# A change to a kernel

A Trainium2 kernel in raw Bass. Each change is traced through the code before it is run; then its result is given, and at the end why.

## The inputs

The reference program's inputs, by name, type and shape:

~~~text
L0_attn_x: float32 [8, 256, 128]
L0_attn_w_kv_down: float32 [128, 128]
L0_attn_w_kv_up: float32 [128, 2048]
L0_attn_w_q: float32 [128, 1024]
L0_attn_w_out: float32 [1024, 128]
L0_ffn_Wqkv: float32 [6, 128, 3072]
L0_ffn_q_scale: float32 [6, 64]
L0_ffn_k_scale: float32 [6, 64]
L0_ffn_Wo: float32 [6, 1024, 128]
L0_ffn_ln_g: float32 [6, 128]
L0_ffn_ln_b: float32 [6, 128]
L0_ffn_W1: float32 [6, 128, 682]
L0_ffn_b1: float32 [6, 682]
L0_ffn_W2: float32 [6, 341, 128]
L0_ffn_b2: float32 [6, 128]
~~~

## The kernel

This version passes the check below. Parts that the changes do not touch are left out, as marked.

~~~python
import itertools
from contextlib import ExitStack
import numpy as np
import concourse.bass as bass
from concourse import mybir
F32 = mybir.dt.float32
BF16 = mybir.dt.bfloat16
F32R = mybir.dt.float32r
ALU = mybir.AluOpType
ACT = mybir.ActivationFunctionType
AX_X = mybir.AxisListType.X
ds = bass.ds
P = 128
NB, T = 8, 256
TT = T // P
DEPTH = 6
H, D = 16, 64
G, HG = 4, 4
HD = H * D
GW = HG * D
STEPS = NB * G
WIN = 32
LN_EXP = "natural_log_exp_and_others"
INNER = P * 4 * 2 // 3
CW = [P, P, INNER - 2 * P]
PAIRS = NB // 2
N_SMALL = 4 * HG + 6 + 3
QK_SCALE = 8.0
NBIG = -1e30
LNS = 2.0 ** 30
ROOT = 2.0 ** 15
EPS = 1e-5
SPANS = [(0, P), (0, 2 * P)]
PT_COLS = 3 * P
KEYS = 2 * WIN
TILES = P // WIN
UNITS = DEPTH * NB
GROUPS = UNITS * G
LAYER = NB * G
MLPS = UNITS // 2
FIRST = -4
def block_of(slot, x):
    return 4 * (slot // 2) + slot % 2 + 2 * x
PT_ON_DVE, PT_ON_ACT = (1, 3), (0, 2)
Q1, Q2, K1, K2, LG, LB, B2, BA, BG, NPAR = 0, 1, 2, 3, 4, 5, 6, 7, 10, 13
CONST = {}
# ... lines 47 to 51 left out
NCONST = _at
def constants():
    c = np.zeros((P, NCONST), np.float32)
    def put(name, a):
        at, n = CONST[name]
        c[:, at:at + n] = a
# ... lines 58 to 64 left out
    for x in range(2):
        r, q = np.arange(KEYS)[None, :], i % WIN
        first = block_of(0, x) == 0
        ok = (r >= q) & (r <= q + WIN) & ((r >= WIN) | (i >= WIN) | (not first))
        parts.append(np.where(ok, 0.0, NBIG))
    put("mask_local", np.concatenate(parts * 2, 1))
    put("blk", i // 32 == np.arange(P)[None, :] // 32)
    put("avg", np.full((P, P), 1.0 / P))
    put("center", np.eye(P) - 1.0 / P)
    half = np.arange(0, D, 2, dtype=np.float32)
    inv = (1.0 / np.float32(10000.0) ** (half / np.float32(D))).astype(np.float32)
    pos = np.arange(T, dtype=np.float32)
    freqs = (pos[None, :] * inv[:, None]).astype(np.float32).astype(np.float64)
    base = ((half + np.float32(0.4 * D)) / np.float32(1.4 * D)).astype(np.float64)
    scale = base[:, None] ** ((pos[None, :] - T // 2) / (WIN // 2)).astype(np.float64)
    cos, sin = np.cos(freqs), np.sin(freqs)
    rot = np.concatenate([cos * scale * (QK_SCALE * ROOT), sin * scale * (QK_SCALE * ROOT), cos / scale * ROOT, sin / scale * ROOT], 1)
    put("rot", np.tile(rot, (HG, 1)))
    return c
def build(nc, x, w_kv_down, w_kv_up, w_q, w_out, Wqkv, q_scale, k_scale, Wo, ln_g, ln_b, W1, b1, W2, b2, const, out):
    with ExitStack() as ctx:
        def sb(name, shape, dt=F32):
            return ctx.enter_context(nc.sbuf_tensor(name, shape, dt))
        def sem(name):
            return ctx.enter_context(nc.semaphore(name))
        consts = sb("consts", [P, NCONST])
        def con(name):
            at, n = CONST[name]
            return consts[:, at:at + n]
# ... lines 94 to 116 left out
        tabs = sb("tabs", [P, 4, 2, T])
# ... lines 118 to 145 left out
        def ln_n(m):
            return late_ln if m >= G else gate[:, 0:2, 0:T]
        def rinv(m):
            return late_rinv if m >= G else gate[:, 0:2, T:2 * T]
        pair_bank = ctx.enter_context(nc.psum_tensor("pair_bank", [P, 2, 512], F32))
        bank = [pair_bank[:, 0, :], pair_bank[:, 1, :]] + [ctx.enter_context(nc.psum_tensor(f"bank{i}", [P, 512], F32)) for i in range(2, 8)]
        B_T, B_M, B_X = bank[2], bank[3], bank[6]
        both = pair_bank[:, :, 0:4 * KEYS].rearrange("p a (k r) -> p a k r", r=KEYS)
        B_S, B_Q, B_K, B_Y, B_N = bank[:4], bank[4], bank[5], bank[6], bank[7]
# ... lines 155 to 159 left out
        names += """spread_zero w_in split_high split_done rot_par_ready q_tabs_ready k_tabs_ready gain_ready gate_bias_ready out_bias_ready
            x_high_ready x_split lk_done lq_done lv_done k_prod q_prod k_square q_square sums_ready k_summed q_summed
            n_done ln_done rinv_ready bound_ready zn_ready z_in0 z_in1 z_in2 z_in3 lv_ready v_late_in0 v_late_in1 v_late_in2 v_late_in3
            scores_done top_ready shifted raised sum_ready part_ready weights_ready turned spread_ready lpv_done lyt_ready
            wo_in0 wo_in1 wo_in2 wo_in3 lwo_done lres_done xc_done xc_ready xc_squared var_done ln_var rstd_ready xh_raw xh_ready
            w1_gate_in w1_up_in w2_in gate_done gate_ready gelu_done up_done hid_ready mlp_done mlp_res""".split()
        S = {n: sem(n) for n in names}
        def after(eng, name, value):
            if not (isinstance(value, int) and value <= 0):
                eng.wait_ge(S[name], value)
        def late_pair(g, has):
            return "s2" in has if g else "post" in has
        def first_batch(step, ph):
            for g in range(G):
                step(ph, -1, ("s1",), g, 1)
        def middle(eng, step, ph):
            for g in range(G):
                step(ph, 0, ("s1", "s2"), g, 0)
            with eng.Fori(0, NB // 2 - 1) as r:
                for odd in (1, 0):
                    for g in range(G):
                        step(ph, 2 * r + 2 - odd, ("s1", "s2", "post"), g, odd)
        def last_batch(step, ph, slot):
            for g in range(G):
                step(ph, NB - 1, ("s2", "post"), g, 1)
                slot(g - G)
        def turn(step, ph, has):
            step(ph, NB, has, 0, 0)
        def stream(slot):
            for s in range(GROUPS):
                slot(s)
        def active(s, first, last):
            return first <= s < last
        def mlp_slot(s, first):
            return s % (2 * G) == first % (2 * G) and first <= s < first + 2 * G * MLPS
        def layer_begun(s, at):
            l, k = divmod(s - at, LAYER)
            return l + 1 if k == 0 and 0 <= l < DEPTH - 1 else 0
        W, N, L = UNITS - 1, GROUPS - 1, MLPS - 1
        UP_BANKS, GATE_BANKS, ROW_BANKS = (0, 1, 4), (3, 2, 5), (5, 7, 7, 0)
        block = ctx.enter_context(nc.Block())
        @block.sync
        def _(sp):
# ... lines 203 to 209 left out
            def gate_weights(l):
                sp.dma_start(w1[:, INNER:2 * INNER], W1[ds(l, 1), :, INNER:2 * INNER].rearrange("a p n -> (a p) n")).then_inc(S["w1_gate_in"], 16)
            def up_weights(l):
                sp.dma_start(w1[:, 0:INNER], W1[ds(l, 1), :, 0:INNER].rearrange("a p n -> (a p) n")).then_inc(S["w1_up_in"], 16)
            def down_weights(l):
                row = W2[ds(l, 1), :, :].rearrange("a p n -> (a p) n")
                sp.dma_start(w2[:, 0:2, :], row[0:2 * P, :].rearrange("(c p) n -> p c n", p=P)).then_inc(S["w2_in"], 16)
                sp.dma_start(w2[0:CW[2], 2, :], row[2 * P:INNER, :]).then_inc(S["w2_in"], 16)
            def qkv_weights(l):
                row = Wqkv[ds(l, 1), :, :].rearrange("a p n -> (a p) n")
                for j in range(3):
                    sp.dma_start(w_qkv[:, j, :], row[:, j * HD:(j + 1) * HD]).then_inc(S["w_in"], 16)
            def out_weights(l, g):
                row = Wo[ds(l, 1), :, :].rearrange("a (c p) n -> p (a c) n", p=P)
                sp.dma_start(wo[:, 2 * g:2 * g + 2, :], row[:, 2 * g:2 * g + 2, :]).then_inc(S[f"wo_in{g}"], 16)
# ... lines 225 to 228 left out
            def small(dst, src):
                nonlocal n_small
                sp.dma_start(dst, src).then_inc(S["small_in"], 16)
                n_small += 1
            def param_rows(j):
                return par_rows[j * DEPTH:(j + 1) * DEPTH]
# ... lines 235 to 248 left out
            def slot(s):
                if active(s, -2, GROUPS - 2):
                    g = (s + 2) % G
                    sp.wait_ge(S["zn_ready"], s + 3)
                    if s + 2 < G:
                        sp.wait_ge(S["qk_done"], HG * (STEPS - G + s + 3))
                    for h in range(HG):
                        for half in range(2):
                            to = 64 * (h % 2) + 32 * half
                            sp.dma_start(zqk[to:to + 32, g, :, h // 2, :], z_norm[32 * h:32 * h + 32, s % 2, :, half, :]).then_inc(S[f"z_in{g}"], 16)
                if active(s, -3, GROUPS - 3):
                    g, odd = (s + 3) % G, (s + 3) // G % 2
                    cols = slice(g * GW, (g + 1) * GW)
                    sp.wait_ge(S["lv_ready"], s + 4)
                    sp.dma_start(v_late[WIN:P, odd, :, cols], v_sb[0:P - WIN, odd, :, cols]).then_inc(S[f"v_late_in{g}"], 16)
                    sp.dma_start(v_late[0:WIN, odd, 1, cols], v_sb[P - WIN:P, odd, 0, cols]).then_inc(S[f"v_late_in{g}"], 16)
                if 0 <= s < G:
                    if s == 0:
                        sp.wait_ge(S["wo_done"], NB + 1)
                    out_weights(0, s)
                l = layer_begun(s, LAYER - 14)
                if l:
                    sp.wait_ge(S["split_done"], G * l)
                    qkv_weights(l)
                for g in range(G):
                    l = layer_begun(s, LAYER - 1 + g)
                    if l:
                        sp.wait_ge(S["lwo_done"], s - 1)
                        out_weights(l, g)
                l = layer_begun(s, LAYER + 8)
                if l:
                    sp.wait_ge(S["gate_done"], 3 * PAIRS * l)
                    gate_weights(l)
                l = layer_begun(s, LAYER + 13)
                if l:
                    sp.wait_ge(S["up_done"], 3 * PAIRS * l)
                    up_weights(l)
                l = layer_begun(s, LAYER + 14)
                if l:
                    sp.wait_ge(S["mlp_done"], PAIRS * l)
                    down_weights(l)
# ... lines 290 to 300 left out
        def _(pool):
# ... lines 302 to 309 left out
            def split_weights(src, g, high, count, done):
                cols = slice(g * GW, (g + 1) * GW)
                pool.tensor_copy(w_high[:, :, cols], src[:, :, cols]).then_inc(S[high], 1)
                pool.wait_ge(S[high], count)
                pool.tensor_tensor(w_low[:, :, cols], src[:, :, cols], w_high[:, :, cols].bitcast(F32), ALU.subtract).then_inc(S[done], 1)
            def normalise(m, idx):
                parity = m % 2
                return pool.tensor_tensor(z_norm[:, parity, idx, :, :], rinv(m)[:, idx, :].unsqueeze(1).broadcast_to([P, 2, T]), z_raw[:, parity, idx, :, :], ALU.mult)
            def rotated(m, parity, idx, prod, mark):
                pool.wait_ge(S[prod], m + 1)
                after(pool, "zn_ready", m - 1)
                for half in range(2):
                    a = pool.tensor_tensor(z_raw[:, parity, idx, half, :], rot_u[:, idx, half, :], rot_v[:, idx, 1 - half, :], ALU.add)
                a.then_inc(S[mark], 1)
            def slot(s):
                one, two = active(s, -4, GROUPS - 4), active(s, -3, GROUPS - 3)
                if s == 0:
                    pool.wait_ge(S["pv_done"], STEPS)
                    pool.memset(spread[:, :, :, :], 0.0).then_inc(S["spread_zero"], 1)
                if one:
                    rotated(s + 4, s % 2, 1, "k_prod", "k_summed")
                if two:
                    pool.wait_ge(S["bound_ready"], s + 4)
                    after(pool, f"z_in{(s + 1) % G}", 16 * 2 * HG * ((s + 1) // G + 1))
                    pool.wait_ge(S["k_summed"], s + 4)
                    normalise(s + 3, 1)
                if one:
                    pool.wait_ge(S["k_square"], s + 5)
                    pool.wait_ge(S["q_square"], s + 5)
                    after(pool, "n_done", s + 4)
                    pool.tensor_tensor(sqs[:, :, :], sq[:, :, 0, :], sq[:, :, 1, :], ALU.add).then_inc(S["sums_ready"], 1)
                if two:
                    pool.wait_ge(S["q_summed"], s + 4)
                    normalise(s + 3, 0).then_inc(S["zn_ready"], 1)
                if one:
                    rotated(s + 4, s % 2, 0, "q_prod", "q_summed")
                for g in range(G):
                    l = layer_begun(s, LAYER - 7 + g)
                    if l:
                        pool.wait_ge(S["w_in"], 16 * 3 * (l + 1))
                        pool.wait_ge(S["lv_done"], s + 4)
                        split_weights(w_qkv, g, "split_high", G * l + g + 1, "split_done")
            def split_causal(i):
                pool.wait_ge(S["xt_ready"], i // 2 + 1)
                after(pool, "q_done", G * i)
                pool.tensor_copy(x_high[:, 0, :], attn[:, i, :]).then_inc(S["cq_high"], 1)
                pool.wait_ge(S["cq_high"], i + 1)
                pool.tensor_tensor(x_low[:, 0, :], attn[:, i, :], x_high[:, 0, :].bitcast(F32), ALU.subtract).then_inc(S["cq_split"], 1)
                pool.wait_ge(S["latent_ready"], i // 2 + 1)
                after(pool, "v_done", G * i)
                pool.tensor_copy(x_high[:, 1, :], xh[:, i, :]).then_inc(S["ck_high"], 1)
                pool.wait_ge(S["ck_high"], i + 1)
                pool.tensor_tensor(x_low[:, 1, :], xh[:, i, :], x_high[:, 1, :].bitcast(F32), ALU.subtract).then_inc(S["ck_split"], 1)
# ... lines 363 to 377 left out
        def _(act):
# ... lines 379 to 391 left out
            def exps(n, pair):
                for h in (2 * pair, 2 * pair + 1):
                    act.wait_ge(S["nm_ready"], HG * n + h + 1)
                    at = 0
                    for t, (k0, w) in enumerate(SPANS):
                        a = act.activation(probs[:, h, t * P + k0:t * P + k0 + w], B_S[h][:, at:at + w], ACT.Exp,
                                           bias=nm[:, h, t:t + 1], accum_out=rsum[:, h, t:t + 1])
                        at += w
                    a.then_inc(S["exp_done"], 1)
            def pt_out(n, pair):
                for h in PT_ON_ACT:
                    if h // 2 == pair:
                        act.wait_ge(S["pt_done"], HG * n + h + 1)
                        after(act, "pv_done", n)
                        act.activation(probs_t[:, h, 0:PT_COLS], B_S[h][:, 0:PT_COLS], ACT.Copy).then_inc(S["pt_act"], 1)
            def values_out(m):
                og, odd = m % G, m // G % 2
                act.wait_ge(S["lv_done"], m + 1)
                after(act, "lpv_done", m - 2 * G + 1)
                if m < 2 * G:
                    act.wait_ge(S["pv_done"], STEPS - G if m < G else STEPS)
                act.activation(v_sb[:, odd, :, og * GW:(og + 1) * GW], B_N[:, :].rearrange("p (t n) -> p t n", t=TT), ACT.Copy).then_inc(S["lv_ready"], 1)
            def causal(ph, b, has, g, odd):
                i = b
                s1, s2 = ("s1" in has), ("s2" in has)
                n, n1 = i * G + g, (i + 1) * G + g
                if s2 and not s1 and g:
                    values_out(g - 1)
                if s1 if g else s2:
                    m, og, oo = n1 - 1, (g - 1) % G, (1 - odd) if g else odd
# ... lines 422 to 441 left out
            def gains(l):
                act.activation(gain[:, :], pars[:, LG:LG + 2, ds(l, 1)].rearrange("p n a -> p (n a)"), ACT.Copy).then_inc(S["gain_ready"], 1)
                act.wait_ge(S["gain_ready"], l + 1)
            def gate_biases(l):
                act.activation(gate_bias[:, :], pars[:, BG:BG + 3, ds(l, 1)].rearrange("p n a -> p (n a)"), ACT.Copy).then_inc(S["gate_bias_ready"], 1)
                act.wait_ge(S["gate_bias_ready"], l + 1)
            def rotary_scales(l):
                act.activation(par_rot[:, 0:LG], pars[:, 0:LG, ds(l, 1)].rearrange("p n a -> p (n a)"), ACT.Copy)
                act.activation(par_rot[:, LG:LG + 2], pars[:, Q2:LG:2, ds(l, 1)].rearrange("p n a -> p (n a)"), ACT.Copy, scale=-1.0).then_inc(S["rot_par_ready"], 1)
            def rotary_tables(l, idx):
                act.wait_ge(S["rot_par_ready"], l + 1)
                for part, c2 in enumerate((2 * idx + 1, LG + idx)):
                    j = 2 * idx + part
                    for half, c in enumerate((2 * idx, c2)):
                        m = act.activation(tabs[:, j, half, :], con("rot")[:, j * T:(j + 1) * T], ACT.Copy, scale=par_rot[:, c:c + 1])
                m.then_inc(S[("q_tabs_ready", "k_tabs_ready")[idx]], 1)
            def squares(m, done, src, idx, mark):
                act.wait_ge(S[done], m + 1)
                after(act, "sums_ready", m)
                act.activation(sq[:, idx, :, :], src[:, :].rearrange("p (a t) -> p a t", a=2), ACT.Square).then_inc(S[mark], 1)
            def spread_out(n):
                act.wait_ge(S["turned"], n + 1)
                after(act, "lpv_done", n)
                tiles = B_T.rearrange("p (h s c) -> p h s c", h=HG, s=TILES)
                for x in range(2):
                    rows = slice(KEYS * x, KEYS * x + KEYS)
                    a = act.activation(spread[rows, :, :, WIN * x:WIN * x + WIN], tiles[rows, :, :, :], ACT.Copy)
                a.then_inc(S["spread_ready"], 1)
            def deviations(w, src):
                act.wait_ge(S["var_done"], w + 1)
                act.activation(ln_v[:, :], src[:, 0:T], ACT.Ln, bias=tiny[:, 1:2]).then_inc(S["ln_var"], 1)
                act.wait_ge(S["ln_var"], w + 1)
                after(act, "xh_raw", w)
                act.activation(rstd[:, :], ln_v[:, :], ACT.Exp, scale=-0.5).then_inc(S["rstd_ready"], 1)
            def gained(w):
                act.wait_ge(S["xh_raw"], w + 1)
                act.activation(xh[:, w % NB, :], xc[:, :], ACT.Identity, bias=gain[:, 1:2], scale=gain[:, 0:1]).then_inc(S["xh_ready"], 1)
            def xc_squares(w):
                act.wait_ge(S["xc_ready"], w + 1)
                after(act, "var_done", w)
                act.activation(xc2[:, :], xc[:, :], ACT.Square).then_inc(S["xc_squared"], 1)
            def output_out(n):
                og = n % G
                act.wait_ge(S["lpv_done"], n + 1)
                after(act, "lwo_done", n + 1 - G)
                act.activation(yt[:, 2 * og:2 * og + 2, :], B_T.rearrange("p (c t) -> p c t", c=2), ACT.Copy).then_inc(S["lyt_ready"], 1)
            def gelus(p):
                act.preload_act_table(ACT.Gelu)
                act.wait_ge(S["gate_ready"], 3 * p + 3)
                act.activation(gate[:, 0:2, :], gate[:, 0:2, :], ACT.Gelu).then_inc(S["gelu_done"], 1)
            def last_gelus(p):
                act.activation(gate[0:CW[2], 2, :], gate[0:CW[2], 2, :], ACT.Gelu).then_inc(S["gelu_done"], 1)
            def slot(s):
                g = s % G
                one, two = active(s, -4, GROUPS - 4), active(s, -3, GROUPS - 3)
                three, four = active(s, 0, GROUPS), active(s, 1, GROUPS + 1)
                normed = g == 0 and active(s, 2 * G, 2 * G + GROUPS)
                if two and s >= 0:
                    values_out(s + 3)
                if s == 1:
                    act.wait_ge(S["spread_zero"], 2)
                if four:
                    spread_out(s - 1)
                if mlp_slot(s, 17):
                    act.preload_act_table_set(LN_EXP)
                if normed:
                    deviations((s - 8) // G, B_M)
                if three:
                    act.wait_ge(S["shifted"], s + 1)
                    act.activation(both, both, ACT.Exp).then_inc(S["raised"], 1)
                if two:
                    m = s + 3
                    act.wait_ge(S["n_done"], m + 1)
                    act.activation(ln_n(m), B_N[:, :].rearrange("p (a t) -> p a t", a=2), ACT.Ln, bias=tiny[:, 0:1], scale=LNS).then_inc(S["ln_done"], 1)
                    act.wait_ge(S["ln_done"], m + 1)
                    after(act, "zn_ready", m)
                    act.activation(rinv(m), ln_n(m), ACT.Exp, scale=-0.5).then_inc(S["rinv_ready"], 1)
                if one:
                    squares(s + 4, "k_prod", B_K, 1, "k_square")
                l = layer_begun(s, LAYER - 5)
                if l:
                    rotary_scales(l)
                    rotary_tables(l, 1)
                l = layer_begun(s, LAYER - 4)
                if l:
                    act.wait_ge(S["q_prod"], LAYER * l)
                    rotary_tables(l, 0)
                if g == 3 and active(s, 7, 7 + GROUPS):
                    xc_squares((s - 7) // G)
                if normed:
                    gained((s - 8) // G)
                if four:
                    output_out(s - 1)
                for c in range(3):
                    if mlp_slot(s, 13 + c):
                        p = (s - 13 - c) // (2 * G)
                        act.wait_ge(S["gate_done"], 3 * p + c + 1)
                        after(act, "hid_ready", 3 * p + c - 2)
                        act.activation(gate[0:CW[c], c, :], B_M[0:CW[c], :], ACT.Identity, bias=gate_bias[0:CW[c], c:c + 1]).then_inc(S["gate_ready"], 1)
                session = mlp_slot(s, 16)
                if session:
                    gelus((s - 16) // (2 * G))
                if one:
                    squares(s + 4, "lq_done", B_Q, 0, "q_square")
                if session:
                    last_gelus((s - 16) // (2 * G))
                l = layer_begun(s, LAYER + 6)
                if l:
                    gains(l)
                l = layer_begun(s, LAYER + 10)
                if l:
                    gate_biases(l)
            first_batch(causal, 0)
            act.wait_ge(S["pars_ready"], 1)
            gains(0)
            gate_biases(0)
            rotary_scales(0)
            rotary_tables(0, 1)
            rotary_tables(0, 0)
            middle(act, causal, 0)
            last_batch(causal, 0, slot)
# ... lines 563 to 565 left out
            deviations(W - 1, B_M)
            output_out(N)
            gained(W - 1)
            gelus(L - 1)
# ... lines 570 to 580 left out
        def _(pe):
# ... lines 582 to 598 left out
            def pt_taken(n, h):
                name, heads = ("pt_dve", PT_ON_DVE) if h in PT_ON_DVE else ("pt_act", PT_ON_ACT)
                after(pe, name, len(heads) * n + heads.index(h) + 1)
# ... lines 602 to 620 left out
            def transpose_probs(n, pair):
                for h in (2 * pair, 2 * pair + 1):
                    pe.wait_ge(S["pn_ready"], HG * n + h + 1)
                    pe.transpose(B_S[h][:, 0:P], probs[:, h, 2 * P:3 * P], ident)
                    pe.transpose(B_S[h][:, P:2 * P], probs[:, h, 0:P], ident)
                    pe.transpose(B_S[h][:, 2 * P:3 * P], probs[:, h, P:2 * P], ident).then_inc(S["pt_done"], 1)
# ... lines 627 to 640 left out
            def project_causal(j, bankx, g, src, mark):
                for half in range(2):
                    cols, dst = slice(g * GW + half * P, g * GW + half * P + P), bankx[:, half * T:(half + 1) * T]
                    pe.matmul(dst, w_high[:, j, cols], x_high[:, src, :], start=True, stop=False)
                    pe.matmul(dst, w_low[:, j, cols], x_high[:, src, :], start=False, stop=False)
                    mm = pe.matmul(dst, w_high[:, j, cols], x_low[:, src, :], start=False, stop=True)
                mm.then_inc(S[mark], 1)
            def causal(ph, b, has, g, odd):
                i = b
                s1, s2, post = ("s1" in has), ("s2" in has), ("post" in has)
                last = s2 and not s1
                n, n1 = i * G + g, (i + 1) * G + g
                late = late_pair(g, has)
                if s2:
                    scores(i, g, 0)
                if late:
                    transpose_probs(n - 1, 1)
                if post and s2 and g:
                    after(pe, "zq_ready", n1 if s1 else i * G + G)
                if post and s2 and g == 1:
                    pe.wait_ge(S["wo_in"], 16)
                    pe.wait_ge(S["yt_ready"], G * i)
# ... lines 663 to 665 left out
                if s1:
# ... lines 667 to 670 left out
                    after(pe, "zk_ready", n1)
                    project_causal(1, B_K, g, 1, "k_done")
                if last:
                    keys(g)
                if late:
                    weigh_values(n - 1, (g - 1) % G, 1, odd if g else 1 - odd)
                if s2:
                    scores(i, g, 1)
                if last and g:
                    norms(g - 1)
                if s2:
                    transpose_probs(n, 0)
                if s1:
                    after(pe, "zq_ready", n1)
                    if post and g == 1:
                        pe.wait_ge(S["res_done"], i)
                    if g == 0:
# ... lines 688 to 703 left out
            def project_group(n):
                og, unit = n % G, n // G
                pe.wait_ge(S["lyt_ready"], n + 1)
                if n % LAYER < G:
                    pe.wait_ge(S[f"wo_in{og}"], 16 * (n // LAYER + 1))
                if og == 0:
                    after(pe, "lres_done", unit)
                if n == 0:
                    pe.wait_ge(S["res_done"], NB)
                for c in (2 * og, 2 * og + 1):
                    mm = pe.matmul(B_X[:, 0:T], wo[:, c, :], yt[:, c, :], start=(c == 0), stop=(c == HD // P - 1))
                mm.then_inc(S["lwo_done"], 1)
            def project_out(bankx):
                for c in range(HD // P):
                    m = pe.matmul(bankx[:, 0:T], wo[:, c, :], yt[:, c, :], start=(c == 0), stop=(c == HD // P - 1))
                m.then_inc(S["wo_done"], 1)
            def keys(m):
                g, unit = m % G, m // G
                if m == 0:
                    pe.wait_ge(S["zk_ready"], STEPS)
                if g == 0:
                    pe.wait_ge(S["x_split"], unit + 1)
                if m % LAYER < G:
                    pe.wait_ge(S["split_done"], G * (m // LAYER) + g + 1)
                project(m, 1, B_K, g, unit % 2, "lk_done", ("k_prod", "k_square"))
            def queries(m):
                if m == 0:
                    pe.wait_ge(S["zq_ready"], STEPS)
                project(m, 0, B_Q, m % G, m // G % 2, "lq_done", ("q_prod", "q_square"))
            def norms(m):
                pe.wait_ge(S["lv_ready"], m + 1)
                if m == 0:
                    pe.wait_ge(S["res_done"], NB - 1)
                pe.wait_ge(S["sums_ready"], m + 1)
                pe.matmul(B_N[:, :], con("blk"), sqs[:, :, :].rearrange("p a t -> p (a t)"), start=True, stop=True).then_inc(S["n_done"], 1)
            def windows(n, unit, g):
                pe.wait_ge(S[f"z_in{g}"], 16 * 2 * HG * (unit + 1))
                after(pe, "weights_ready", n)
                for a in range(2):
                    pe.matmul(bank[a][:, 0:4 * KEYS], ident_b[:, :], mask_b["local"][:, :], start=True, stop=True)
                for pair in range(2):
                    for x in range(2):
                        for tile in range(TILES):
                            j = block_of(tile, x)
                            k0, skip = max(WIN * (j - 1), 0), WIN if j == 0 else 0
                            at = (2 * pair + x) * KEYS
                            for a in range(2):
                                rows = slice(D * a, D * a + D)
                                mm = pe.matmul(bank[a][WIN * tile:WIN * tile + WIN, at + skip:at + KEYS], zqk[rows, g, 0, pair, WIN * j:WIN * j + WIN],
                                               zqk[rows, g, 1, pair, k0:WIN * (j + 1)], start=False, stop=True,
                                               tile_position=(D * a, WIN * tile), skip_group_check=True)
                mm.then_inc(S["scores_done"], 1)
            def turn_windows(n):
                pe.wait_ge(S["weights_ready"], n + 1)
                after(pe, "lyt_ready", n)
                for h in range(HG):
                    m = pe.transpose(B_T[:, h * P:(h + 1) * P], scored[:, h % 2, 2 * (h // 2):2 * (h // 2) + 2, :].rearrange("p x r -> p (x r)"), ident)
                m.then_inc(S["turned"], 1)
            def weigh_windows(n, unit, g, odd):
                pe.wait_ge(S["lv_ready"], n + 1)
                pe.wait_ge(S[f"v_late_in{g}"], 32 * (unit + 1))
                pe.wait_ge(S["spread_ready"], n + 1)
                for pair, tile, a in itertools.product(range(2), range(TILES), range(2)):
                    h, t = 2 * pair + a, tile // 2
                    f = slice(g * GW + h * D, g * GW + (h + 1) * D)
                    y = B_T[D * a:D * a + D, T * pair:T * pair + T].rearrange("p (t x s c) -> p t s x c", t=TT, x=2, s=2)
                    mm = pe.matmul(y[:, t, tile % 2, :, :], (v_sb if tile % 2 else v_late)[:, odd, t, f], spread[:, h, tile, :], start=True, stop=True,
                                   tile_position=(0, D * a), skip_group_check=True)
                mm.then_inc(S["lpv_done"], 1)
            def project(m, j, bankx, g, odd, mark, taken):
                for name in taken:
                    after(pe, name, m)
                for half in range(2):
                    cols, dst = slice(g * GW + half * P, g * GW + half * P + P), bankx[:, half * T:(half + 1) * T]
                    pe.matmul(dst, w_high[:, j, cols], x_high[:, odd, :], start=True, stop=False)
                    pe.matmul(dst, w_low[:, j, cols], x_high[:, odd, :], start=False, stop=False)
                    mm = pe.matmul(dst, w_high[:, j, cols], x_low[:, odd, :], start=False, stop=True)
                mm.then_inc(S[mark], 1)
            def values(m, g, odd):
                if m == 0:
                    pe.wait_ge(S["v_ready"], STEPS)
                after(pe, "ln_done", m)
                cols = slice(g * GW, (g + 1) * GW)
                for t in range(TT):
                    dst, tokens = B_N[:, t * GW:(t + 1) * GW], slice(t * P, (t + 1) * P)
                    pe.matmul(dst, x_high[:, odd, tokens], w_high[:, 2, cols], start=True, stop=False)
                    pe.matmul(dst, x_high[:, odd, tokens], w_low[:, 2, cols], start=False, stop=False)
                    mm = pe.matmul(dst, x_low[:, odd, tokens], w_high[:, 2, cols], start=False, stop=True)
                mm.then_inc(S["lv_done"], 1)
            def slot(s):
                g = s % G
                one, two = active(s, -4, GROUPS - 4), active(s, -3, GROUPS - 3)
                four = active(s, 1, GROUPS + 1)
                if s == 1:
                    pe.wait_ge(S["spread_zero"], 2)
                if four:
                    turn_windows(s - 1)
                if active(s, 0, GROUPS):
                    windows(s, s // G, g)
                if one:
                    keys(s + 4)
                if s == 0:
                    pe.wait_ge(S["yt_ready"], STEPS)
                    project_out(B_Y)
                if active(s, 2, GROUPS + 2):
                    project_group(s - 2)
                if two:
                    norms(s + 3)
                if four:
                    weigh_windows(s - 1, (s - 1) // G, (s - 1) % G, (s - 1) // G % 2)
                for c in range(3):
                    if mlp_slot(s, 13 + c):
                        p = (s - 13 - c) // (2 * G)
                        b = 2 * p % NB
                        if c == 0:
                            pe.wait_ge(S["xh_ready"], 2 * p + 2)
                            after(pe, "mlp_res", p)
                            if p % PAIRS == 0:
                                pe.wait_ge(S["w1_gate_in"], 16 * (p // PAIRS + 1))
                        else:
                            pe.wait_ge(S["gate_ready"], 3 * p + c)
                        if c == 2:
                            pe.wait_ge(S["xc_ready"], min(2 * p + 3, UNITS))
                        at = INNER + c * P
                        pe.matmul(B_M[0:CW[c], :], w1[:, at:at + CW[c]], xh[:, b:b + 2, :].rearrange("p a t -> p (a t)"), start=True, stop=True).then_inc(S["gate_done"], 1)
                    if mlp_slot(s, 17 + c):
                        p = (s - 17 - c) // (2 * G)
                        b = 2 * p % NB
                        if c == 0:
                            pe.wait_ge(S["gate_ready"], 3 * p + 3)
                            pe.wait_ge(S["ln_var"], min(2 * p + 3, UNITS))
                            if p % PAIRS == 0:
                                pe.wait_ge(S["w1_up_in"], 16 * (p // PAIRS + 1))
                        else:
                            pe.wait_ge(S["hid_ready"], 3 * p + c)
                        if c == 2:
                            pe.wait_ge(S["xc_ready"], min(2 * p + 4, UNITS))
                        at = c * P
                        pe.matmul(B_M[0:CW[c], :], w1[:, at:at + CW[c]], xh[:, b:b + 2, :].rearrange("p a t -> p (a t)"), start=True, stop=True).then_inc(S["up_done"], 1)
                if mlp_slot(s, 20):
                    p = (s - 20) // (2 * G)
                    if p % PAIRS == 0:
                        pe.wait_ge(S["w2_in"], 32 * (p // PAIRS + 1))
                    pe.wait_ge(S["hid_ready"], 3 * p + 3)
                    pe.wait_ge(S["ln_var"], min(2 * p + 4, UNITS))
                    for c in range(3):
                        mm = pe.matmul(B_M[:, :], w2[0:CW[c], c, :], hid[0:CW[c], c, :], start=(c == 0), stop=(c == 2))
                    mm.then_inc(S["mlp_done"], 1)
                if one:
                    queries(s + 4)
                if one:
                    values(s + 4, g, (s + 4) // G % 2)
                if g == 2 and active(s, 6, 6 + GROUPS):
                    w, b = (s - 6) // G, (s - 6) // G % NB
                    pe.wait_ge(S["lres_done"], w + 1)
                    after(pe, "ln_var", w)
                    if s % (2 * G) == 2:
                        after(pe, "hid_ready", 3 * (s - 18) // (2 * G) + 2)
                    else:
                        after(pe, "gate_ready", 3 * (s - 14) // (2 * G) + 2)
                    pe.matmul(B_M[:, 0:T], con("center"), xs[:, b, 0:T], start=True, stop=True).then_inc(S["xc_done"], 1)
                if g == 3 and active(s, 7, 7 + GROUPS):
                    w = (s - 7) // G
                    pe.wait_ge(S["xc_squared"], w + 1)
# ... lines 868 to 880 left out
            def rows(p):
                pe.wait_ge(S["fin_sum"], p + 1)
                for k in range(2 * TT):
                    m = pe.transpose(bank[ROW_BANKS[p]][:, k * P:(k + 1) * P], xh[:, 2 * p + k // 2, (k % 2) * P:(k % 2 + 1) * P], ident)
                m.then_inc(S["fin_done"], 1)
            def hidden(p, c, at, bankx, mark):
                b = 2 * p % NB
                pe.matmul(bankx[0:CW[c], :], w1[:, at + c * P:at + c * P + CW[c]], xh[:, b:b + 2, :].rearrange("p a t -> p (a t)"),
                          start=True, stop=True).then_inc(S[mark], 1)
            turn_windows(N)
            project_group(N - 1)
            weigh_windows(N, W, G - 1, W % 2)
            pe.wait_ge(S["q_prod"], GROUPS)
            pe.wait_ge(S["q_square"], GROUPS)
            for c in range(3):
                hidden(L - 1, c, 0, bank[UP_BANKS[c]], "up_done")
            pe.wait_ge(S["k_prod"], GROUPS)
            pe.wait_ge(S["k_square"], GROUPS)
            rows(0)
            project_group(N)
# ... lines 901 to 927 left out
        def _(dve):
# ... lines 929 to 932 left out
            NT = NB * TT
            dve.wait_ge(S["x_in"], 16)
            dve.tensor_reduce(stats[:, 0, :], x_rows[:, :, :], AX_X, ALU.add).then_inc(S["mean"], 1)
            dve.wait_ge(S["mean"], 1)
            dve.tensor_scalar(stats[:, 1, :], stats[:, 0, :], 1.0 / P, None, ALU.mult).then_inc(S["mean"], 1)
            dve.wait_ge(S["mean"], 2)
            dve.tensor_tensor(xn_rows[:, :, :], x_rows[:, :, :], stats[:, 1, :].unsqueeze(2).broadcast_to([P, NT, P]), ALU.subtract).then_inc(S["centred"], 1)
# ... lines 940 to 952 left out
            def maxima(n, pair):
                for h in (2 * pair, 2 * pair + 1):
                    dve.wait_ge(S["qk_done"], HG * n + h + 1)
                    at = 0
                    for t, (k0, w) in enumerate(SPANS):
                        m = dve.tensor_reduce(nm[:, h, t:t + 1], B_S[h][:, at:at + w], AX_X, ALU.max, negate=True)
                        at += w
                    m.then_inc(S["nm_ready"], 1)
            def probabilities(n, pair):
                heads = slice(2 * pair, 2 * pair + 2)
                dve.wait_ge(S["exp_done"], HG * n + 2 * pair + 2)
                dve.reciprocal(rrec[:, heads, :], rsum[:, heads, :]).then_inc(S["rrec_ready"], 1)
                dve.wait_ge(S["rrec_ready"], 2 * n + pair + 1)
                for h in (2 * pair, 2 * pair + 1):
                    for t, (k0, w) in enumerate(SPANS):
                        seen = probs[:, h, t * P + k0:t * P + k0 + w]
                        m = dve.tensor_scalar(seen, seen, rrec[:, h, t:t + 1], None, ALU.mult)
                    m.then_inc(S["pn_ready"], 1)
            def pt_out(n, pair):
                for h in PT_ON_DVE:
                    if h // 2 == pair:
                        dve.wait_ge(S["pt_done"], HG * n + h + 1)
                        after(dve, "pv_done", n)
                        dve.tensor_copy(probs_t[:, h, 0:PT_COLS], B_S[h][:, 0:PT_COLS]).then_inc(S["pt_dve"], 1)
            def causal(ph, b, has, g, odd):
# ... lines 978 to 982 left out
                if late_pair(g, has):
                    pt_out(n - 1, 1)
                if post and s2 and g == 1:
                    dve.wait_ge(S["wo_done"], i + 1)
                    dve.tensor_copy(attn[:, ds(b - 1, 1), :].rearrange("p a t -> p (a t)"), (B_Q if s1 else B_N)[:, 0:T]).then_inc(S["res_done"], 1)
# ... lines 988 to 991 left out
                if s1:
                    dve.wait_ge(S["k_done"], n1 + 1)
                    after(dve, "qk_done", HG * (n1 + 1 - G))
                    dve.tensor_copy(zqk[:, g, 1, :, :], B_K[:, :].rearrange("p (a t) -> p a t", a=2)).then_inc(S["zk_ready"], 1)
                if s2:
                    probabilities(n, 1)
            def by_block(a):
                return a[:, :, :].rearrange("p (a b) x -> p a (b x)", a=2)
            def shift_windows(n):
                dve.wait_ge(S["scores_done"], n + 1)
                dve.tensor_reduce(by_block(nm), both, AX_X, ALU.max, negate=True).then_inc(S["top_ready"], 1)
                dve.wait_ge(S["top_ready"], n + 1)
                dve.tensor_tensor(both, both, by_block(nm).unsqueeze(3).broadcast_to([P, 2, 4, KEYS]), ALU.add).then_inc(S["shifted"], 1)
            def weigh_down(n):
                dve.wait_ge(S["raised"], n + 1)
                dve.tensor_reduce(by_block(rsum), both, AX_X, ALU.add).then_inc(S["sum_ready"], 1)
                dve.wait_ge(S["sum_ready"], n + 1)
                dve.reciprocal(by_block(rrec), by_block(rsum)).then_inc(S["part_ready"], 1)
                dve.wait_ge(S["part_ready"], n + 1)
                after(dve, "turned", n)
                dve.tensor_tensor(scored[:, :, :, :], both, by_block(rrec).unsqueeze(3).broadcast_to([P, 2, 4, KEYS]), ALU.mult).then_inc(S["weights_ready"], 1)
            def rotate(m, idx, src, done, taken, mark):
                dve.wait_ge(S[done], m + 1)
                after(dve, taken, m)
                if m % LAYER == 0:
                    dve.wait_ge(S[("q_tabs_ready", "k_tabs_ready")[idx]], m // LAYER + 1)
                src = src[:, :].rearrange("p (a t) -> p a t", a=2)
                dve.tensor_tensor(rot_u[:, idx, :, :], src, tabs[:, 2 * idx, :, :], ALU.mult)
                dve.tensor_tensor(rot_v[:, idx, :, :], src, tabs[:, 2 * idx + 1, :, :], ALU.mult).then_inc(S[mark], 1)
            def split_input(unit, b, odd):
                src = xs[:, b, 0:T]
                dve.tensor_copy(x_high[:, odd, :], src).then_inc(S["x_high_ready"], 1)
                dve.wait_ge(S["x_high_ready"], unit + 1)
                dve.tensor_tensor(x_low[:, odd, :], src, x_high[:, odd, :].bitcast(F32), ALU.subtract).then_inc(S["x_split"], 1)
            def mlp_residual(p, bankx):
                b = 2 * p % NB
                dve.wait_ge(S["mlp_done"], p + 1)
                for rows, at in ((slice(0, 64), 0), (slice(64, P), 1)):
                    dst = xs[rows, b:b + 2, at:at + T]
                    a = dve.scalar_tensor_tensor(out=dst, in0=bankx[rows, :].rearrange("p (a t) -> p a t", a=2), scalar=out_bias[rows, 0:1], in1=dst, op0=ALU.add, op1=ALU.add)
                a.then_inc(S["mlp_res"], 1)
            def centred_out(w):
                dve.wait_ge(S["xc_done"], w + 1)
                after(dve, "xh_ready", w)
                dve.tensor_copy(xc[:, :], B_M[:, 0:T]).then_inc(S["xc_ready"], 1)
            def normed_out(w):
                dve.wait_ge(S["rstd_ready"], w + 1)
                dve.tensor_tensor(xc[:, :], xc[:, :], rstd[:, :], ALU.mult).then_inc(S["xh_raw"], 1)
            def residual(w):
                b = w % NB
                dve.wait_ge(S["lwo_done"], G * (w + 1))
                for rows, at in ((slice(0, 64), 0), (slice(64, P), 1)):
                    dst = xs[rows, b, at:at + T]
                    a = dve.tensor_tensor(dst, B_X[rows, 0:T], dst, ALU.add)
                a.then_inc(S["lres_done"], 1)
            def hidden_out(p, c, bankx, gelus):
                dve.wait_ge(S["up_done"], 3 * p + c + 1)
                dve.wait_ge(S["gelu_done"], gelus)
                after(dve, "mlp_done", p)
                dve.scalar_tensor_tensor(out=hid[0:CW[c], c, :], in0=bankx[0:CW[c], :], scalar=out_bias[0:CW[c], 1 + c:2 + c],
                                         in1=gate[0:CW[c], c, :], op0=ALU.add, op1=ALU.mult).then_inc(S["hid_ready"], 1)
            def whole(p):
                dve.wait_ge(S["mlp_res"], MLPS - PAIRS + p + 1)
                for rows, at in ((slice(0, 64), 0), (slice(64, P), 1)):
                    a = dve.tensor_tensor(xh[rows, 2 * p:2 * p + 2, :], xs[rows, 2 * p:2 * p + 2, at:at + T], attn[rows, 2 * p:2 * p + 2, :], ALU.add)
                a.then_inc(S["fin_sum"], 1)
            def rows_out(p):
                dve.wait_ge(S["fin_done"], p + 1)
                tiles = slice(2 * TT * p, 2 * TT * (p + 1))
                dve.tensor_tensor(xn_rows[:, tiles, :], bank[ROW_BANKS[p]][:, :].rearrange("p (k c) -> p k c", c=P), x_rows[:, tiles, :], ALU.add).then_inc(S["rows_ready"], 1)
            def out_biases(l):
                dve.tensor_copy(out_bias[:, :], pars[:, B2:B2 + 4, ds(l, 1)].rearrange("p n a -> p (n a)")).then_inc(S["out_bias_ready"], 1)
                dve.wait_ge(S["out_bias_ready"], l + 1)
            def slot(s):
                g = s % G
                one, two, three = active(s, -4, GROUPS - 4), active(s, -3, GROUPS - 3), active(s, 0, GROUPS)
                if mlp_slot(s, 21):
                    mlp_residual((s - 21) // (2 * G), B_M)
                if g == 3 and active(s, 7, 7 + GROUPS):
                    centred_out((s - 7) // G)
                if three:
                    shift_windows(s)
                if one:
                    rotate(s + 4, 1, B_K, "lk_done", "k_summed", "k_prod")
                if g == 0 and active(s, 8, 8 + GROUPS):
                    normed_out((s - 8) // G)
                if three:
                    weigh_down(s)
                if two:
                    dve.wait_ge(S["rinv_ready"], s + 4)
                    dve.tensor_scalar(rinv(s + 3), rinv(s + 3), 1e12 / ROOT, None, ALU.min).then_inc(S["bound_ready"], 1)
                if s == 0:
                    dve.wait_ge(S["wo_done"], NB + 1)
                    dve.tensor_copy(attn[:, NB - 1, :], B_Y[:, 0:T]).then_inc(S["res_done"], 1)
                if g == 1 and active(s, 5, 5 + GROUPS):
                    residual((s - 5) // G)
                if g == 0 and active(s, -4, GROUPS - 8):
                    unit = (s + 8) // G
                    after(dve, "lv_done", G * (unit - 1))
                    after(dve, "mlp_res", (s + 8 - LAYER) // (2 * G) + 1)
                    split_input(unit, (s + 8) // G % NB, (s + 8) // G % 2)
                for c in range(3):
                    if mlp_slot(s, 17 + c):
                        p = (s - 17 - c) // (2 * G)
                        hidden_out(p, c, B_M, 2 * p + (2 if c == 2 else 1))
                if one:
                    rotate(s + 4, 0, B_Q, "q_square", "q_summed", "q_prod")
                l = layer_begun(s, LAYER + 15)
                if l:
                    out_biases(l)
            dve.wait_ge(S["latent_ready"], PAIRS)
            first_batch(causal, 0)
            dve.wait_ge(S["pars_ready"], 1)
            out_biases(0)
            middle(dve, causal, 0)
            dve.wait_ge(S["v_done"], STEPS)
            split_input(0, 0, 0)
            last_batch(causal, 0, slot)
            turn(causal, 0, ("post",))
# ... lines 1111 to 1138 left out
_INS = ["L0_attn_x", "L0_attn_w_kv_down", "L0_attn_w_kv_up", "L0_attn_w_q", "L0_attn_w_out", "L0_ffn_Wqkv",
        "L0_ffn_q_scale", "L0_ffn_k_scale", "L0_ffn_Wo", "L0_ffn_ln_g", "L0_ffn_ln_b", "L0_ffn_W1", "L0_ffn_b1",
        "L0_ffn_W2", "L0_ffn_b2"]
def kernel(**inputs):
# ... lines 1143 to 1153 left out
    args = [nc.dram_tensor(n, a.shape, F32, kind="ExternalInput").ap() for n, a in arrays.items()]
    out = nc.dram_tensor("out_0", (NB, T, P), F32, kind="ExternalOutput").ap()
# ... lines 1156 to 1159 left out
~~~

## The check

Each version is built for the chip and then run in the instruction-level simulator with its race detector on. The run must end, and the outputs must be finite and agree with the reference within bounds. A version can fail by a data race, a semaphore race, a deadlock, NaN or inf, wrong values, a read of memory that it has not written, or a refusal by the build. The simulator fills memory that was never written with NaN and refuses most reads of bytes that still belong to an earlier tile.

## Change 1, to the kernel above

~~~diff
--- before.py
+++ after.py
@@ -326,8 +326,6 @@
                 if s == 0:
                     pool.wait_ge(S["pv_done"], STEPS)
                     pool.memset(spread[:, :, :, :], 0.0).then_inc(S["spread_zero"], 1)
-                if one:
-                    rotated(s + 4, s % 2, 1, "k_prod", "k_summed")
                 if two:
                     pool.wait_ge(S["bound_ready"], s + 4)
                     after(pool, f"z_in{(s + 1) % G}", 16 * 2 * HG * ((s + 1) // G + 1))
@@ -342,6 +340,7 @@
                     pool.wait_ge(S["q_summed"], s + 4)
                     normalise(s + 3, 0).then_inc(S["zn_ready"], 1)
                 if one:
+                    rotated(s + 4, s % 2, 1, "k_prod", "k_summed")
                     rotated(s + 4, s % 2, 0, "q_prod", "q_summed")
                 for g in range(G):
                     l = layer_begun(s, LAYER - 7 + g)
@@ -496,12 +495,12 @@
                 one, two = active(s, -4, GROUPS - 4), active(s, -3, GROUPS - 3)
                 three, four = active(s, 0, GROUPS), active(s, 1, GROUPS + 1)
                 normed = g == 0 and active(s, 2 * G, 2 * G + GROUPS)
-                if two and s >= 0:
-                    values_out(s + 3)
                 if s == 1:
                     act.wait_ge(S["spread_zero"], 2)
                 if four:
                     spread_out(s - 1)
+                if two and s >= 0:
+                    values_out(s + 3)
                 if mlp_slot(s, 17):
                     act.preload_act_table_set(LN_EXP)
                 if normed:
@@ -509,6 +508,8 @@
                 if three:
                     act.wait_ge(S["shifted"], s + 1)
                     act.activation(both, both, ACT.Exp).then_inc(S["raised"], 1)
+                if four:
+                    output_out(s - 1)
                 if two:
                     m = s + 3
                     act.wait_ge(S["n_done"], m + 1)
@@ -516,12 +517,6 @@
                     act.wait_ge(S["ln_done"], m + 1)
                     after(act, "zn_ready", m)
                     act.activation(rinv(m), ln_n(m), ACT.Exp, scale=-0.5).then_inc(S["rinv_ready"], 1)
-                if one:
-                    squares(s + 4, "k_prod", B_K, 1, "k_square")
-                l = layer_begun(s, LAYER - 5)
-                if l:
-                    rotary_scales(l)
-                    rotary_tables(l, 1)
                 l = layer_begun(s, LAYER - 4)
                 if l:
                     act.wait_ge(S["q_prod"], LAYER * l)
@@ -530,8 +525,6 @@
                     xc_squares((s - 7) // G)
                 if normed:
                     gained((s - 8) // G)
-                if four:
-                    output_out(s - 1)
                 for c in range(3):
                     if mlp_slot(s, 13 + c):
                         p = (s - 13 - c) // (2 * G)
@@ -543,8 +536,13 @@
                     gelus((s - 16) // (2 * G))
                 if one:
                     squares(s + 4, "lq_done", B_Q, 0, "q_square")
+                    squares(s + 4, "k_prod", B_K, 1, "k_square")
                 if session:
                     last_gelus((s - 16) // (2 * G))
+                l = layer_begun(s, LAYER - 5)
+                if l:
+                    rotary_scales(l)
+                    rotary_tables(l, 1)
                 l = layer_begun(s, LAYER + 6)
                 if l:
                     gains(l)
@@ -800,17 +798,15 @@
                     turn_windows(s - 1)
                 if active(s, 0, GROUPS):
                     windows(s, s // G, g)
-                if one:
-                    keys(s + 4)
                 if s == 0:
                     pe.wait_ge(S["yt_ready"], STEPS)
                     project_out(B_Y)
                 if active(s, 2, GROUPS + 2):
                     project_group(s - 2)
+                if four:
+                    weigh_windows(s - 1, (s - 1) // G, (s - 1) % G, (s - 1) // G % 2)
                 if two:
                     norms(s + 3)
-                if four:
-                    weigh_windows(s - 1, (s - 1) // G, (s - 1) % G, (s - 1) // G % 2)
                 for c in range(3):
                     if mlp_slot(s, 13 + c):
                         p = (s - 13 - c) // (2 * G)
@@ -850,8 +846,8 @@
                         mm = pe.matmul(B_M[:, :], w2[0:CW[c], c, :], hid[0:CW[c], c, :], start=(c == 0), stop=(c == 2))
                     mm.then_inc(S["mlp_done"], 1)
                 if one:
+                    keys(s + 4)
                     queries(s + 4)
-                if one:
                     values(s + 4, g, (s + 4) // G % 2)
                 if g == 2 and active(s, 6, 6 + GROUPS):
                     w, b = (s - 6) // G, (s - 6) // G % NB
@@ -1065,21 +1061,16 @@
             def slot(s):
                 g = s % G
                 one, two, three = active(s, -4, GROUPS - 4), active(s, -3, GROUPS - 3), active(s, 0, GROUPS)
+                if three:
+                    shift_windows(s)
                 if mlp_slot(s, 21):
                     mlp_residual((s - 21) // (2 * G), B_M)
                 if g == 3 and active(s, 7, 7 + GROUPS):
                     centred_out((s - 7) // G)
-                if three:
-                    shift_windows(s)
-                if one:
-                    rotate(s + 4, 1, B_K, "lk_done", "k_summed", "k_prod")
                 if g == 0 and active(s, 8, 8 + GROUPS):
                     normed_out((s - 8) // G)
                 if three:
                     weigh_down(s)
-                if two:
-                    dve.wait_ge(S["rinv_ready"], s + 4)
-                    dve.tensor_scalar(rinv(s + 3), rinv(s + 3), 1e12 / ROOT, None, ALU.min).then_inc(S["bound_ready"], 1)
                 if s == 0:
                     dve.wait_ge(S["wo_done"], NB + 1)
                     dve.tensor_copy(attn[:, NB - 1, :], B_Y[:, 0:T]).then_inc(S["res_done"], 1)
@@ -1094,7 +1085,11 @@
                     if mlp_slot(s, 17 + c):
                         p = (s - 17 - c) // (2 * G)
                         hidden_out(p, c, B_M, 2 * p + (2 if c == 2 else 1))
+                if two:
+                    dve.wait_ge(S["rinv_ready"], s + 4)
+                    dve.tensor_scalar(rinv(s + 3), rinv(s + 3), 1e12 / ROOT, None, ALU.min).then_inc(S["bound_ready"], 1)
                 if one:
+                    rotate(s + 4, 1, B_K, "lk_done", "k_summed", "k_prod")
                     rotate(s + 4, 0, B_Q, "q_square", "q_summed", "q_prod")
                 l = layer_begun(s, LAYER + 15)
                 if l:
~~~

### Trace

1. The diff, in order.
- Pool: `rotated(...,1,"k_prod","k_summed")` moves behind `zn_ready` (rot_u/rot_v index 1, z_raw).
- ACT: `values_out` moves behind `spread_out` (v_sb, B_N). `output_out` moves ahead of the Ln (B_T, yt). K `squares` follow Q `squares`. K rotary tables go behind `last_gelus` (par_rot, tabs).
- PE: `keys` moves down to `queries` (B_K, bank 5). `weigh_windows` goes before `norms` (B_T, B_N).
- DVE: `shift_windows` goes first. The rinv bound and the K `rotate` go near the end.

2. Pool: can delaying rotated K starve the sums? Slot 0 waits `bound_ready` 4 and `k_summed` 4; the latter comes from slot -1, m=3. It then waits `k_square` 5, which needs `k_prod` 5 from DVE, and `q_square` 5, which needs `lq_done` 5 from PE; neither needs `k_summed` 5. DVE's K rotate (m=4) waits `k_summed` 4, posted already. For z_raw, m=4 writes parity 0, last read by normalise(2); `after(pool,"zn_ready",m-1)` asks for 3. This closes.

3. First slot, s=-4. DVE `bound` is inactive, and `split_input(1)` has a zero `lv_done` threshold. K rotate waits `lk_done` 1, from `keys(0)` in PE's causal step. ACT does Q squares on `lq_done` 1, then K squares on `k_prod` 1. PE's `keys(1)` then gets `k_prod` 1 and `k_square` 1. The `queries` call of this step lies in left-out lines; DVE's Q rotate already required its result in the same slot.

4. A steady trip, s=20, as a cycle hunt. PE: turn(19), windows(20), project_group(18) on `lyt_ready` 19 (ACT slot 19), weigh(19) on `spread_ready` 20, norms(23) on `lv_ready` 24 and `sums_ready` 24 (Pool slot 19). ACT: spread_out(19) on `turned` 20, values_out(23) on `lv_done` 24 (PE slot 19), Exp on `shifted` 21, output_out(19) on `lpv_done` 20, Ln on `n_done` 24. DVE: shift, weigh_down, bound on `rinv_ready` 24, K rotate on `lk_done` 25. PE's keys(24) need `k_prod` and `k_square` 24, from slot 19. Every edge points back or to something already issuable, so no cycle.

5. B_T: does `weigh_windows` overwrite unread transposes? It waits `spread_ready` n+1, after ACT read B_T. The next `turn_windows` waits `lyt_ready` n. `output_out` guards yt with `lwo_done` n+1-G. B_N: norms follow `lv_ready`, and values(m) follow `ln_done` m.

6. B_K bank: DVE reads on `lk_done`; ACT reads only on `k_prod` m+1, after DVE. The next `keys` waits both. B_Q stays the reverse: ACT first, DVE on `q_square`. The Trainium skill's PSUM text makes even two reads of a bank collide, and these are serialised.

7. zqk reuse: SP slot s overwrites group m=s+2, last read by windows(s-2). `zn_ready` s+3 needs `bound_ready` s+3 from DVE slot s-1, still issued after weigh_down(s-1), whose data comes from windows(s-1). For s=2 that covers windows(0).

8. MLP on B_M. mlp_residual(0) in slot 21 follows shift_windows(21), which needs PE's windows(21), placed before the gate matmul waiting on `mlp_res` 1. The center matmul of slot 22 waits `lres_done` 5, posted later in DVE slot 21 than mlp_residual. Slot 15's third gate matmul waits `xc_ready` 3, and centred_out(2) is in DVE slot 15. In slot 18 the center matmul needs `hid_ready` 2 from hidden_out, before DVE's moved bound.

9. Gelu session, slot 16: last_gelus now sits behind K squares(20), which wait `k_prod` 21 from DVE slot 16. hidden_out needs `gelu_done` 2 only in slot 19. Square was already run between the Gelus. The LN_EXP reload stays ahead of slot 17's deviations and Exp; the moved output copy and values copy need no anchor table.

10. Layer change, l=1: K tables are rewritten in slot 27. Group 31's K rotate must have finished; K squares(31), `k_prod` 32, still precede them on ACT. rotate(32) is in slot 28 and waits `k_tabs_ready` 2. Q tables in slot 28 wait `q_prod` 32. w_high columns for g=0 are split in Pool slot 25 on `lv_done` 29; keys still precede values on PE, so that count covers group 28's keys.

11. Slot 1: ACT's values_out(4) now follows `spread_zero` 2; PE already waits for that before anything in slot 1. The other increment is in left-out lines. Slot 0: windows(0), then project_out, give DVE `wo_done` 9 after weigh_down(0).

12. Tail: after slot 191, PE tests `k_prod`, `k_square`, `q_prod`, `q_square` at GROUPS before bank reuse. The last moved K work is slot 187. The storage of late_ln and late_rinv is not shown, and nothing is concluded from it.

13. No fault found. The riskiest new access is the delayed K read of B_K by two engines, closed by `squares(s + 4, "k_prod", ...)` and keys' wait on `("k_prod", "k_square")`. The forecast is a pass.

Verdict before the run: it passes the check (chance of passing: 89 in 100).

### Result

The version passed the check. It also gave the right result on a Trainium2 chip.

## Why change 1 passed

A near version failed with a data race:

~~~text
RaceCondition: Single-core race (core 0)
WRITE(tabs) without proper synchronization with prior op READ(tabs) which is DVE instruction #1047, but this WRITE is only synchronized with DVE instructions through #1040.
Prior Instruction I-33330 : DVE TensorTensor wait:S[k_summed]>=31 out=[dt.float32@rot_u_set+512:[[1024, 128], [1, 512]]] in=[dt.float32@bank5_set:[[512, 128], [1, 512]], dt.float32@tabs_set+1024:[[2048, 128], [1, 512]]] op=AluOpType.mult 
[cut]
~~~

From that version to this one:

~~~diff
--- before.py
+++ after.py
@@ -518,8 +518,4 @@
                     after(act, "zn_ready", m)
                     act.activation(rinv(m), ln_n(m), ACT.Exp, scale=-0.5).then_inc(S["rinv_ready"], 1)
-                l = layer_begun(s, LAYER - 5)
-                if l:
-                    rotary_scales(l)
-                    rotary_tables(l, 1)
                 l = layer_begun(s, LAYER - 4)
                 if l:
@@ -544,4 +540,8 @@
                 if session:
                     last_gelus((s - 16) // (2 * G))
+                l = layer_begun(s, LAYER - 5)
+                if l:
+                    rotary_scales(l)
+                    rotary_tables(l, 1)
                 l = layer_begun(s, LAYER + 6)
                 if l:
~~~

The change could most easily have broken the K rotary tables. `tabs` has one copy, and `layer_begun(s, LAYER - 5)` makes ACT rewrite its K part in slot 27 for layer 1. DVE reads the old tables last in `rotate(31, 1, ...)`, also slot 27. `rotary_tables` waits only on `rot_par_ready`, which ACT itself increments. ACT's protection is the earlier `squares(31, "k_prod", ...)`, whose `act.wait_ge(S[done], m + 1)` demands `k_prod` 32, posted by that rotate's second multiply.

This version moves the squares behind the Q squares and puts the table block after them. The near version left the block ahead, so ACT had waited only for `k_prod` 31, from slot 26.

The message fits: the unprotected reader is a DVE multiply with `wait:S[k_summed]>=31`, output `rot_u_set+512` (index 1), input `bank5_set` and `tabs_set+1024` (table 2, the first K table). That is the first multiply of `rotate(31)`. The kernel before the change had the same squares directly ahead of the block.

The deciding rule comes from the message and the code: a write by ACT must be ordered by a semaphore after DVE's last read. The Trainium skill likewise says that engines synchronise only through semaphores. This version also gave the right result on a chip.

The trace in hindsight. The forecast was right. Step 10 decided it: K tables rewritten in slot 27, with "K squares(31), `k_prod` 32, still precede them on ACT", exactly the order that the near version lacked. Step 13 named the B_K reads as the riskiest access instead, though the same squares line closes both.

Step 9 is false in "slot 17's deviations": `normed` needs `g == 0`, and slot 17 has g = 1; deviations run in slots 16 and 20. The Exp of slot 17 does follow the reload.

Step 3 rested partly on the left-out `queries` call, and step 11 on the other, left-out `spread_zero` increment. Step 12 left the storage of `late_ln` and `late_rinv` open. The pass settles these doubts for the simulator, and the chip run agrees.

To carry over. When a block that rewrites a single-copy table, or the neighbouring call whose wait protects it, is moved on an engine, check that the wait for the other engine's last read of the old table still comes before the rewrite.
